# A change to a kernel

A Trainium2 kernel in raw Bass for eight cores. Each change is traced through the code before it is run; then its result is given, and at the end why.

## The inputs

The reference program's inputs, by name, type and shape, before any split over the cores:

~~~text
x: float32 [4, 512, 512]
ctx_1024: float32 [4, 512, 256]
g_xattn: float32 [2]
g_ffn: float32 [2]
L0_xattn_Wq: float32 [128, 256]
L0_xattn_bq: float32 [128]
L0_xattn_Wk: float32 [128, 256]
L0_xattn_bk: float32 [128]
L0_ffn_w_gate_up: float32 [4096, 512]
L0_ffn_w_down: float32 [512, 2048]
L1_xattn_Wq: float32 [512, 2048]
L1_xattn_Wk: float32 [256, 2048]
L1_xattn_Wv: float32 [256, 2048]
L1_xattn_Wo: float32 [2048, 512]
L1_xattn_gq: float32 [128]
L1_xattn_gk: float32 [128]
L1_ffn_gate_w: float32 [512, 8]
L1_ffn_w1: float32 [8, 512, 256]
L1_ffn_b1: float32 [8, 256]
L1_ffn_w2: float32 [8, 256, 512]
L1_ffn_b2: float32 [8, 512]
L1_ffn_shared_w1: float32 [512, 512]
L1_ffn_shared_b1: float32 [512]
L1_ffn_shared_w2: float32 [512, 512]
L1_ffn_shared_b2: float32 [512]
~~~

## The kernel

This version passes the check below. Parts that the changes do not touch are left out, as marked.

~~~python
from contextlib import ExitStack
import numpy as np
from concourse import mybir
F32 = mybir.dt.float32
F32R = mybir.dt.float32r
ALU = mybir.AluOpType
ACT = mybir.ActivationFunctionType
AX_X = mybir.AxisListType.X
CORES = 8
P = 128
B, S, D = 4, 512, 512
N = B * S // CORES
HALVES = S // N
T = N // P
SC = S // P
DC = D // P
CC = 256 // P
INTER = 2048
GCOLS = 256
IC = GCOLS // P
SWIGLU_GROUPS = INTER // GCOLS
H, HD = 16, 128
PAIRS = H // 2
QUADS = H // 4
E = 8
EXPERT_GROUPS = E + 2
EPS = 1e-5
B2_ROWS = 64 + E + 1
TILE = 1024
COL_BQ, COL_BK, COL_GQ, COL_GK, COL_B1 = 4, 5, 6, 7, 8
NCOL = COL_B1 + EXPERT_GROUPS * IC
RAW_SLOTS, RING = 3, 4
WARM_UP, KEEP_WARM = 9, (7, 1)
SWIGLU_FILL = {
# ... lines 35 to 43 left out
SWIGLU_ORDER = []
# ... lines 45 to 47 left out
EVAC_ORDER = []
# ... lines 49 to 62 left out
HEAD_FILL = [("V", 0, t) for t in range(4)] + [("V", 1, t) for t in range(4)] + [("K", 0, 0), ("K", 0, 1)]
HEAD_BANKS = [0, 1, 2, 3, 0, 1, 2, 3, 0, 1]
GAP_FILL = [("V", 2, t) for t in range(4)] + [("V", 3, t) for t in range(4)]
KV_TASKS = [x for x in HEAD_FILL + SWIGLU_ORDER + GAP_FILL if x[0] in ("K", "KT", "V")]
GAP_BANKS = [2, 3, 6, 7] + [2, 3, 6, 7, 3, 6, 0, 1]
KV_BANK = HEAD_BANKS + [2 + n % 2 for n in range(len(KV_TASKS) - len(HEAD_BANKS) - len(GAP_BANKS))] + GAP_BANKS
OUT_FIRST = {h: [(h - 1, t) for t in range(T)] for h in range(1, H)}
for _h, _late in ((9, []), (10, []), (11, []), (12, []), (13, [(8, 1), (9, 1)]), (14, [(10, 1)]), (15, [(11, 1)])):
    OUT_FIRST[_h] = [(_h - 1, 0)] + _late
OUT_EARLY, OUT_LAST = [(13, 1)], [(12, 1), (15, 0), (14, 1), (15, 1)]
OUT_ORDER = [x for h in range(1, H - 1) for x in OUT_FIRST[h]] + OUT_EARLY + OUT_FIRST[H - 1] + OUT_LAST
QUERY_LEAD = 3
FIRST_RELEASES = {h: [("Wq", h // 2 + 1)] for h in range(1, 12, 2)}
SECOND_RELEASES = {h: [("Wo", h // 2 - 1)] for h in range(3, 10, 2)}
FIRST_RELEASES[14] = [("Wo", 4), ("Wq", 7)]
SECOND_RELEASES[15] = [("Wo", 5)]
ATTENTION_TILES = [("Wq", 1)] + [x for p in range(2, PAIRS) for x in (("Wq", p), ("Wo", p - 2))] + [
    ("Wo", PAIRS - 2), ("Wo", PAIRS - 1)]
EXPERT_TILES = [("w1", 0)] + [x for g in range(1, EXPERT_GROUPS) for x in (("w1", g), ("w2", g - 1))] + [
    ("w2", EXPERT_GROUPS - 1)]
LAST_PARTS = [(t, slice(0, D)) for t in range(T - 1)] + [(T - 1, slice(n * D // 2, (n + 1) * D // 2)) for n in range(2)]
SWIGLU_TILES = [(x[0], x[1]) for x in SWIGLU_ORDER if x[0] in "gud" or (x[0] in ("K", "V") and x[2] == 3)]
TILES = [("V", 0), ("V", 1), ("K", 0)] + [x for x in SWIGLU_TILES if x != ("K", 0)] + [("V", 2), ("Wq", 0), ("V", 3)] + ATTENTION_TILES + EXPERT_TILES
TILE_AT = {tile: i for i, tile in enumerate(TILES)}
LO_ON_VECTOR = [tile[0] in ("g", "d", "w2") and tile != ("g", 0) or tile in (("V", 1), ("K", 1), ("K", 2), ("V", 2), ("u", 1)) for tile in TILES]
def lo_count(i):
    return LO_ON_VECTOR[:i + 1].count(LO_ON_VECTOR[i])
def wo_count(h, t):
    return OUT_ORDER.index((h, t)) + 1
def kv_at(task):
    return KV_TASKS.index(task)
def kv_done(n):
    return KV_BANK[:n + 1].count(KV_BANK[n])
def kv_count(kind, task):
    return [x[0] for x in KV_TASKS[:kv_at(task) + 1]].count(kind)
def three(nc, out, a_hi, a_lo, b_hi, b_lo, first, last):
    nc.tensor.matmul(out, a_hi, b_hi, start=first, stop=False)
    nc.tensor.matmul(out, a_hi, b_lo, start=False, stop=False)
    return nc.tensor.matmul(out, a_lo, b_hi, start=False, stop=last)
def expert_parts(g):
    return LAST_PARTS if g == EXPERT_GROUPS - 1 else [(t, slice(0, D)) for t in range(T)]
def f32(ap):
    return ap.bitcast(F32)
def build(nc, x_in, ctx_in, wa_in, wkv_in, wb_in, wc_in, wd_in, cols_in, gate_in, b2_in, out):
    ctx = ExitStack()
    with ctx:
        def sb(name, shape, dt=F32):
            return ctx.enter_context(nc.sbuf_tensor(name, shape, dt))
        def sem(name):
            return ctx.enter_context(nc.semaphore(name))
        X = sb("X", [P, T, D])
        XN = sb("XN", [P, T, D])
        P32 = XN
        RAW = sb("RAW", [P, RAW_SLOTS, TILE])
        SQ = sb("SQ", [P, 4 * (HD + 1)])
        SQ_K = SQ[:, :].rearrange("p (h d) -> p h d", h=4)
        IDENT = sb("IDENT", [P, P])
        COLS = sb("COLS", [P, NCOL])
        GATE_RAW = sb("GATE_RAW", [P, DC, E])
        B2_RAW = sb("B2_RAW", [B2_ROWS, D])
        TRI = sb("TRI", [P, E, E])
        TG = sb("TG", [P, 4])
        GQK = sb("GQK", [P, 1])
        ONE = sb("ONE", [P, 2])
        WARM = sb("WARM", [P, 2])
        ST = sb("ST", [P, T, 6])
        MV = sb("MV", [P, T, 2])
        VE = sb("VE", [P, T])
        RSTD = sb("RSTD", [P, T])
        SHIFT = sb("SHIFT", [P, T])
        NHALF = sb("NHALF", [P, 4 * SC])
        NMAX = sb("NMAX", [P, SC])
        SUMS = sb("SUMS", [P, SC])
        RSUM = sb("RSUM", [P, SC])
        NB = sb("NB", [P, T])
        SSK = sb("SSK", [P, SC, 4])
        RK = sb("RK", [P, SC, 4])
        VQ = sb("VQ", [P, 2 * T])
        SQ_Q = sb("SQ_Q", [P, 2, HD + 1])
        RQ = sb("RQ", [P, 2, 2, T])
        XTh = sb("XTh", [P, DC, N], F32R)
        XTl = sb("XTl", [P, DC, N], F32R)
        W_hi = sb("W_hi", [P, RING, TILE], F32R)
        W_lo = sb("W_lo", [P, RING, TILE], F32R)
        CP = sb("CTX_OR_PROBS", [P, 2, TILE], F32R)
        QH = sb("HIDDEN_OR_QUERIES", [P, 2, 512], F32R)
        KT = sb("KT", [P, H * 2 * S], F32R)
        V012 = sb("V012", [P, 3, 2, SC, 512], F32R)
        with nc.sbuf_tensor("WORK", [P, 4096], F32) as WORK:
            pass
        V3 = sb("V3", [P, 2, SC, 512], F32R)
        PS = ctx.enter_context(nc.psum_tensor("PS", [P, 8, 512], F32))
# ... lines 155 to 157 left out
        def keys(h):
            return KT[:, 2 * S * h:2 * S * h + S], KT[:, 2 * S * h + S:2 * S * (h + 1)]
        def values(q):
            v = V012[:, q] if q < 3 else V3
            return v[:, 0], v[:, 1]
# ... lines 163 to 171 left out
        kv_mm = sem("kv_mm")
        kv_free = {bank: sem(f"kv_free{bank}") for bank in (0, 1, 2, 3, 6, 7)}
# ... lines 174 to 179 left out
        q_mm, q_cp, q_pow, q_sq, qt_mm, q_hi, q_lo, vq, rq, s_mm, c_max, c_nb, c_exp, c_rsum, c_nrm, c_t_mm, c_t_hi, c_t_lo = (
            sem("c_" + n) for n in ("q_mm", "q_cp", "q_pow", "q_sq", "qt_mm", "q_hi", "q_lo", "vq", "rq", "s_mm", "max", "nb", "exp", "rsum", "nrm",
                                    "t_mm", "t_hi", "t_lo"))
        pv_mm, o_hi, o_lo, wo_mm, c_acc = (sem("c_" + n) for n in ("pv_mm", "o_hi", "o_lo", "wo_mm", "acc"))
        gate_ld, b2_zero, gate_hi, gate_lo, b2_hi, b2_lo, tri = (
            sem("d_" + n) for n in ("gate_ld", "b2_zero", "gate_hi", "gate_lo", "b2_hi", "b2_lo", "tri"))
        lgt_mm, lgt, lg_mm, lg, gate_exp, gate_step, gates, gt_mm, gt_hi, gt_lo = (
            sem("d_" + n) for n in ("lgt_mm", "lgt", "lg_mm", "lg", "gate_exp", "gate_step", "gates", "gt_mm", "gt_hi", "gt_lo"))
        e1_mm, e32, e_hi, e_lo, e2_mm, d_acc, stored = (
            sem("d_" + n) for n in ("e1_mm", "e32", "e_hi", "e_lo", "e2_mm", "acc", "stored"))
        def tile_source(tile):
            kind, k = tile
            if kind in ("K", "V"):
                return wkv_in[k, "KV".index(kind)]
            if kind in ("g", "u", "d"):
                return wb_in[k, "gud".index(kind)]
            if kind in ("Wq", "Wo"):
                return wc_in[k, ("Wq", "Wo").index(kind)]
            return wd_in[k, ("w1", "w2").index(kind)]
        def tile_done(tile):
            kind, k = tile
            return {"K": (kv_mm, 0), "V": (kv_mm, 0), "g": (g_mm, k + 1), "u": (u_mm, k + 1), "d": (d_mm, T * (k + 1)),
                    "Wq": (q_mm, 2 * k + 2), "Wo": (wo_mm, max(wo_count(2 * k + j, t) for j in range(2) for t in range(T)) if kind == "Wo" else 0), "w1": (e1_mm, IC * (k + 1)),
                    "w2": (e2_mm, T * (k + 1))}[kind] if kind not in ("K", "V") else (kv_mm, kv_at((kind, k, 3)) + 1)
        def raw_of(i):
            slot = (i + 2) % RAW_SLOTS
            return slot, (i + 2) // RAW_SLOTS + (slot > 0)
        def parts(tile):
            slot = TILE_AT[tile] % RING
            return W_hi[:, slot, :], W_lo[:, slot, :]
        def wait_tile(pe, tile):
            i = TILE_AT[tile]
            pe.wait_ge(w_lo[LO_ON_VECTOR[i]], lo_count(i))
        def tile_hi(act, i):
            slot, loads = raw_of(i)
            act.wait_ge(raw_ld[slot], 16 * loads)
            if i >= RING:
                act.wait_ge(*tile_done(TILES[i - RING]))
            nc.scalar.activation(W_hi[:, i % RING, :], RAW[:, slot, :], ACT.Copy).then_inc(w_hi, 1)
        def tile_lo(eng, ops, i):
            eng.wait_ge(w_hi, i + 1)
            ops.tensor_tensor(W_lo[:, i % RING, :], RAW[:, raw_of(i)[0], :], f32(W_hi[:, i % RING, :]),
                              ALU.subtract).then_inc(w_lo[LO_ON_VECTOR[i]], 1)
        def lo_after(eng, ops, tile):
            i = TILE_AT[tile] + RING
            if i < len(TILES) and LO_ON_VECTOR[i] == (ops is nc.vector):
                tile_lo(eng, ops, i)
        def tile_after(act, tile):
            i = TILE_AT[tile] + RING
            if i < len(TILES):
                tile_hi(act, i)
        MIX_BANK = 4
        LN_BANKS = [[2, 3], [6, 7], [4, 5], [4, 5]]
        HALF_BANKS = [5, 6]
        def ln_stats(dve, k, t):
            nc.vector.bn_stats(ST[:, t, :], X[:, t, :]).then_inc(ln_stat, 1)
            dve.wait_ge(ln_stat, T * k + t + 1)
            nc.vector.bn_aggr(MV[:, t, :], ST[:, t, :]).then_inc(ln_mv, 1)
        def ln_rsqrt(pool, k, t):
            pool.wait_ge(ln_mv, T * k + t + 1)
            nc.gpsimd.tensor_scalar(VE[:, t:t + 1], MV[:, t, 1:2], EPS, None, ALU.add).then_inc(ln_ve, 1)
            pool.wait_ge(ln_ve, T * k + t + 1)
            nc.gpsimd.tensor_tensor(RSTD[:, t:t + 1], VE[:, t:t + 1], NHALF[:, 0:1], ALU.pow).then_inc(ln_rstd, 1)
        def ln_minus_mean(pool, k, t):
            pool.wait_ge(ln_rstd, T * k + t + 1)
            nc.gpsimd.tensor_scalar(SHIFT[:, t:t + 1], MV[:, t, 0:1], RSTD[:, t:t + 1], -1.0, ALU.mult,
                                    ALU.mult).then_inc(ln_shift, 1)
        def ln_scale_scalar(act, t, shifts):
            act.wait_ge(ln_shift, shifts)
            nc.scalar.activation(XN[:, t, :], X[:, t, :], ACT.Identity, bias=SHIFT[:, t:t + 1],
                                 scale=RSTD[:, t:t + 1]).then_inc(ln_xn, 1)
        def ln_scale(dve, k, t):
            dve.wait_ge(ln_rstd, T * k + t + 1)
            nc.vector.tensor_scalar(XN[:, t, :], X[:, t, :], MV[:, t, 0:1], RSTD[:, t:t + 1], ALU.subtract,
                                    ALU.mult).then_inc(ln_xn, 1)
        def ln_transpose(pe, k, t):
            pe.wait_ge(ln_xn, T * k + t + 1)
            for c in range(DC):
                last = nc.tensor.transpose(PS[:, LN_BANKS[k][t], c * P:(c + 1) * P], XN[:, t, c * P:(c + 1) * P], IDENT[:, :])
            last.then_inc(ln_tr, 1)
        def ln_tile(k, t):
            rows = slice(t * P, (t + 1) * P)
            return PS[:, LN_BANKS[k][t], :].rearrange("p (c n) -> p c n", c=DC), XTh[:, :, rows], XTl[:, :, rows]
        def ln_hi_part(act, k, t):
            bank, hi, _ = ln_tile(k, t)
            act.wait_ge(ln_tr, T * k + t + 1)
            nc.scalar.activation(hi, bank, ACT.Copy).then_inc(ln_hi, 1)
        def ln_lo_part(dve, k, t):
            bank, hi, lo = ln_tile(k, t)
            dve.wait_ge(ln_hi, T * k + t + 1)
            nc.vector.tensor_tensor(lo, bank, f32(hi), ALU.subtract).then_inc(ln_lo, 1)
        def kv_products(pe, task, which):
# ... lines 272 to 274 left out
            for k in which:
# ... lines 276 to 278 left out
                    pe.wait_ge(w_hi, TILE_AT[(kind, q)] + 1)
                x, w = ((CTh, wh), (CTl, wh), (CTh, wl))[k]
                for c in range(CC):
                    last = nc.tensor.matmul(PS[:, KV_BANK[kv_at(task)], :], x[:, c, rows], w[:, c * 512:(c + 1) * 512],
                                            start=c == 0 and k == 0, stop=c == CC - 1 and k == 2)
            return last
        def ln_scale_half(dve, n):
            part = slice(n * 2 * P, (n + 1) * 2 * P)
            dve.wait_ge(ln_rstd, T * 4)
            nc.vector.tensor_scalar(XN[:, 1, part], X[:, 1, part], MV[:, 1, 0:1], RSTD[:, 1:2], ALU.subtract,
                                    ALU.mult).then_inc(ln_xn, 1)
        def ln_transpose_half(pe, n):
            pe.wait_ge(ln_xn, T * 3 + 2 + n)
            for c in (2 * n, 2 * n + 1):
                last = nc.tensor.transpose(PS[:, HALF_BANKS[n], c * P:(c + 1) * P], XN[:, 1, c * P:(c + 1) * P], IDENT[:, :])
            last.then_inc(ln_tr, 1)
        def ln_half(n):
            cs, rows = slice(2 * n, 2 * n + 2), slice(P, 2 * P)
            bank = PS[:, HALF_BANKS[n], :].rearrange("p (c n) -> p c n", c=DC)
            return bank[:, cs], XTh[:, cs, rows], XTl[:, cs, rows]
        def ln_hi_half(act, n):
            bank, hi, _ = ln_half(n)
            act.wait_ge(ln_tr, T * 3 + 2 + n)
            nc.scalar.activation(hi, bank, ACT.Copy).then_inc(ln_hi, 1)
        def ln_lo_half(dve, n):
            bank, hi, lo = ln_half(n)
            dve.wait_ge(ln_hi, T * 3 + 2 + n)
            nc.vector.tensor_tensor(lo, bank, f32(hi), ALU.subtract).then_inc(ln_lo, 1)
        def kv_tensor(pe, task):
            kind, q, t = task
            n = kv_at(task)
            bank = KV_BANK[n]
            if task in (("V", 0, 2), ("V", 0, 3)):
                pe.wait_ge(a_qk_lo, 3)
            if task in (("V", 1, 2), ("V", 1, 3)):
                pe.wait_ge(ln_lo, t - 1)
            if kv_done(n) > 1:
                pe.wait_ge(kv_free[bank], kv_done(n) - 1)
            if kind == "KT":
                for c in range(SC):
                    pe.wait_ge(k_norm, SC * q + c + 1)
                    last = nc.tensor.transpose(PS[:, bank, c * P:(c + 1) * P], K32[:, c, t * HD:(t + 1) * HD], IDENT[:, :])
            else:
                kv_products(pe, task, (0, 1))
                last = kv_products(pe, task, (2,))
            last.then_inc(kv_mm, 1)
        def kv_scalar(act, task):
            kind, q, t = task
            n = kv_at(task)
            act.wait_ge(kv_mm, n + 1)
            bank = PS[:, KV_BANK[n], :]
            if kind == "K":
                nc.scalar.activation(K32[:, t, :], bank, ACT.Copy).then_inc(kv_free[KV_BANK[n]], 1)
            elif kind == "KT":
                nc.scalar.activation(keys(4 * q + t)[0], bank, ACT.Copy, scale=GQK[:, 0:1]).then_inc(kt_hi, 1)
            else:
                nc.scalar.activation(values(q)[0][:, t, :], bank, ACT.Copy).then_inc(v_hi, 1)
        def k_square(act, q, t):
            at = kv_at(("K", q, t))
            act.wait_ge(kv_free[KV_BANK[at]], kv_done(at))
            if q or t:
                act.wait_ge(k_sum, SC * q + t)
            nc.scalar.activation(SQ_K[:, :, 0:HD], K32[:, t, :].rearrange("p (h d) -> p h d", h=4), ACT.Square).then_inc(k_pow, 1)
        def kv_vector(dve, task):
            kind, q, t = task
            n = kv_at(task)
            bank = PS[:, KV_BANK[n], :]
            if kind == "K":
                dve.wait_ge(k_pow, SC * q + t + 1)
                if q:
                    dve.wait_ge(k_rms, SC * (q - 1) + t + 1)
                if q == 0 and t == 0:
                    dve.wait_ge(k_eps, 1)
                nc.vector.tensor_reduce(SSK[:, t, :], SQ_K[:, :, :], AX_X, ALU.add).then_inc(k_sum, 1)
            elif kind == "KT":
                kh, kl = keys(4 * q + t)
                dve.wait_ge(kt_hi, kv_count("KT", task))
                nc.vector.scalar_tensor_tensor(kl, bank, GQK[:, 0:1], f32(kh), ALU.mult, ALU.subtract).then_inc(
                    kv_free[KV_BANK[n]], 1)
            else:
                vh, vl = values(q)
                dve.wait_ge(v_hi, kv_count("V", task))
                nc.vector.tensor_tensor(vl[:, t, :], bank, f32(vh[:, t, :]), ALU.subtract).then_inc(kv_free[KV_BANK[n]], 1)
        def k_scale(pool, q, t):
            n = SC * q + t + 1
            pool.wait_ge(k_sum, n)
            nc.gpsimd.tensor_tensor(RK[:, t, :], SSK[:, t, :], NHALF[:, 0:4], ALU.pow).then_inc(k_rms, 1)
            pool.wait_ge(k_rms, n)
            k = K32[:, t, :].rearrange("p (h d) -> p h d", h=4)
            nc.gpsimd.tensor_tensor(k, k, RK[:, t, :].unsqueeze(2).to_broadcast([P, 4, HD]), ALU.mult).then_inc(k_norm, 1)
        AP32 = WORK[:, 0:2048].rearrange("p (t n) -> p t n", t=SC)
        APTh = KT[:, 8192:10240].rearrange("p (c m) -> p c m", c=SC)
# ... lines 371 to 375 left out
        SIL = WORK[:, 0:512]
        Hh, Hl = (QH[:, k, :].rearrange("p (i n) -> p i n", i=IC) for k in range(2))
        Qh, Ql = (QH[:, k, :].rearrange("p (h n) -> p h n", h=2) for k in range(2))
        def head_parts(h):
            at = 2 * S * h
            return KT[:, at:at + N], KT[:, at + N:at + 2 * N]
        EH = [[KT[:, 2048 * s + 512 * k:2048 * s + 512 * (k + 1)].rearrange("p (i n) -> p i n", i=IC) for k in range(2)]
# ... lines 383 to 386 left out
        def expert_bank(g, n):
            return E2_BANK[g % 2] + n if n < T else E2_BANK[1 - g % 2]
        BIAS = [COLS[:, COL_BQ:COL_BQ + 1], COLS[:, COL_BK:COL_BK + 1]]
        QK_PARTS = [(0, slice(0, S), 2), (1, slice(0, S // 2), 3), (1, slice(S // 2, S), 0)]
        GATE_BANK, UP_BANK = [6, 4], [7, 5]
        Q_BANK, O_BANK, S_BANK, T_BANK = 2, 3, 4, 6
        LG_BANK, GT_BANK, E1_BANK, E2_BANK = 0, 1, [2, 3], [4, 6]
        E32 = [PS[:, bank, :] for bank in E1_BANK]
        Q32 = SQ
        LOG = SQ[:, 0:16].rearrange("p (t e) -> p t e", t=T)
        RANK = SQ[:, 16:32].rearrange("p (t e) -> p t e", t=T)
        GATES = SQ[:, 192:384].rearrange("p (t k e) -> p t k e", t=T, k=3)
        GS = SQ[:, 50:66].rearrange("p (t e) -> p t e", t=T)
        LGT = SQ[0:E, 128:128 + N]
        LMAX, GSUM = SQ[:, 66:68], SQ[:, 68:70]
        CMP, CEQ = (SQ[:, 192 + 128 * k:320 + 128 * k].rearrange("p (t e j) -> p t e j", t=T, e=E) for k in range(2))
        def load_context(eng, c):
            eng.dma_start(RAW[:, 0, c * S:(c + 1) * S], ctx_in[:, c * S:(c + 1) * S]).then_inc(ctx_ld[c], 16)
        with nc.Block() as block:
            @block.sync
            def _(sp):
# ... lines 408 to 412 left out
                for i, tile in enumerate(TILES):
                    if i == 1:
                        sp.dma_start(X[:, 0, :], x_in[0:P, :]).then_inc(x_ld[0], 16)
                        sp.wait_ge(ctx_lo, CC)
                    if i == 2:
                        sp.dma_start(X[:, 1, :], x_in[P:2 * P, :]).then_inc(x_ld[1], 16)
                        sp.wait_ge(wa_lo, 1)
                    if i >= RAW_SLOTS:
                        sp.wait_ge(w_lo[LO_ON_VECTOR[i - RAW_SLOTS]], lo_count(i - RAW_SLOTS))
                    sp.dma_start(RAW[:, raw_of(i)[0], :], tile_source(tile)).then_inc(raw_ld[raw_of(i)[0]], 16)
                    if tile == ("Wq", 0):
                        sp.dma_start(GATE_RAW[:, :, :], gate_in).then_inc(gate_ld, 16)
                        sp.wait_ge(b2_zero, 1)
                        for k in range(3):
                            sp.dma_start(B2_RAW[32 * k:32 * k + E + 1, :], b2_in).then_inc(gate_ld, 16)
                for n, (t, part) in enumerate(LAST_PARTS):
                    sp.wait_ge(d_acc, T * (EXPERT_GROUPS - 1) + n + 1)
# ... lines 430 to 432 left out
            def _(pool):
                nc.gpsimd.memset(IDENT[:, :], 0.0).then_inc(setup, 1)
                pool.wait_ge(setup, 1)
                nc.gpsimd.affine_select(out=IDENT[:, :], in_=IDENT[:, :], compare_op=ALU.not_equal, fill=1.0,
                                        base=0, pattern=[[-1, P]], channel_multiplier=1).then_inc(setup, 1)
                nc.gpsimd.memset(ONE[:, :], 1.0).then_inc(setup, 1)
                nc.gpsimd.memset(NHALF[:, :], -0.5).then_inc(setup, 1)
                pool.wait_ge(setup, 4)
                nc.gpsimd.memset(SQ_K[:, :, HD:HD + 1], HD * EPS).then_inc(k_eps, 1)
                nc.gpsimd.memset(SQ_Q[:, :, HD:HD + 1], HD * EPS).then_inc(vq, 1)
                nc.gpsimd.memset(B2_RAW[:, :], 0.0).then_inc(b2_zero, 1)
                nc.gpsimd.memset(TRI[:, :, :], 1.0).then_inc(tri, 1)
                pool.wait_ge(tri, 1)
                nc.gpsimd.affine_select(out=TRI[:, :, :], in_=TRI[:, :, :], compare_op=ALU.is_gt, fill=0.0, base=0,
                                        pattern=[[1, E], [-1, E]], channel_multiplier=0).then_inc(tri, 1)
                def tile_after(tile):
                    lo_after(pool, nc.gpsimd, tile)
                def query_rms(p):
                    pool.wait_ge(q_sq, T * (p + 1))
                    if p >= 2:
                        pool.wait_ge(c_exp, T * 2 * (p - 1))
                    nc.gpsimd.tensor_tensor(RQ[:, p % 2].rearrange("p h t -> p (h t)"), VQ[:, :], NHALF[:, 0:2 * T],
                                            ALU.pow).then_inc(rq, 1)
# ... lines 456 to 469 left out
                for kind, *which in EVAC_ORDER:
                    if kind == "K":
                        k_scale(pool, *which)
                    elif kind == "split":
                        if which[0] == ("d", SWIGLU_GROUPS - 2):
                            for t in range(T):
                                ln_rsqrt(pool, 2, t)
                            pool.wait_ge(ln_xn, T * 3)
                        tile_after(which[0])
                tile_after(("V", 2))
                query_rms(0)
                tile_after(("Wq", 0))
                tile_after(("V", 3))
                for h in range(H):
                    if h % 2 and h + 1 < H:
                        query_rms((h + 1) // 2)
# ... lines 486 to 490 left out
                tile_after(("Wo", PAIRS - 2))
                tile_after(("Wo", PAIRS - 1))
# ... lines 493 to 495 left out
            def _(act):
                load_context(act, 0)
                for c in range(CC):
                    act.wait_ge(ctx_ld[c], 16)
                    nc.scalar.activation(CTh[:, c, :], RAW[:, 0, c * S:(c + 1) * S], ACT.Copy).then_inc(ctx_hi, 1)
                act.wait_ge(cols_ld, 16)
                nc.scalar.activation(TG[:, :], COLS[:, 0:4], ACT.Tanh).then_inc(tanh_done, 1)
# ... lines 503 to 506 left out
                def attention_exp(t):
                    act.wait_ge(a_max, t + 1)
                    nc.scalar.activation(AP32[:, t, :], PS[:, 4 + t, :], ACT.Exp, bias=NMAX[:, t:t + 1],
                                         accum_out=SUMS[:, t:t + 1]).then_inc(a_exp, 1)
                def attention_hi(c):
                    act.wait_ge(a_t_mm, c + 1)
                    nc.scalar.activation(APTh[:, c, :], PS[:, 4 + c, :], ACT.Copy).then_inc(a_t_hi, 1)
                attention_exp(0)
                attention_exp(1)
# ... lines 516 to 545 left out
                def hidden_hi(g):
                    act.wait_ge(h32, g + 1)
                    if g:
                        act.wait_ge(d_mm, T * g)
                    nc.scalar.activation(QH[:, 0, :], PS[:, UP_BANK[g % 2], :], ACT.Copy).then_inc(h_hi, 1)
                for block_ in EVAC_ORDER:
                    kind, g = block_[:2]
# ... lines 553 to 569 left out
                def copy_queries(p, t):
                    act.wait_ge(q_mm, T * p + t + 1)
                    if p:
                        act.wait_ge(qt_mm, p)
                    pair = slice(t * 2 * HD, (t + 1) * 2 * HD)
                    nc.scalar.activation(Q32[:, pair], PS[:, Q_BANK, pair], ACT.Copy).then_inc(q_cp, 1)
                def square_queries(p, t):
                    act.wait_ge(q_cp, T * p + t + 1)
                    if p or t:
                        act.wait_ge(q_sq, T * p + t)
                    pair = slice(t * 2 * HD, (t + 1) * 2 * HD)
                    nc.scalar.activation(SQ_Q[:, :, 0:HD], Q32[:, pair].rearrange("p (j d) -> p j d", j=2), ACT.Square).then_inc(q_pow, 1)
                def split_queries(p):
                    act.wait_ge(qt_mm, p + 1)
                    if p:
                        act.wait_ge(s_mm, T * 2 * p)
                    nc.scalar.activation(QH[:, 0, :], PS[:, Q_BANK, :], ACT.Copy).then_inc(q_hi, 1)
                def exps(h, t):
                    act.wait_ge(c_nb, T * h + t + 1)
                    nc.scalar.activation(PS[:, S_BANK + t, :], PS[:, S_BANK + t, :], ACT.Exp, bias=NB[:, t:t + 1],
                                         scale=RQ[:, h // 2 % 2, h % 2, t:t + 1],
                                         accum_out=SUMS[:, t:t + 1]).then_inc(c_exp, 1)
                def head_hi(h):
                    act.wait_ge(pv_mm, h + 1)
                    nc.scalar.activation(head_parts(h)[0], PS[:, O_BANK, 0:N], ACT.Copy).then_inc(o_hi, 1)
                for task in GAP_FILL[:3]:
                    kv_scalar(act, task)
# ... lines 597 to 607 left out
                kv_scalar(act, GAP_FILL[6])
                exps(0, 0)
                exps(0, 1)
                kv_scalar(act, GAP_FILL[7])
                copy_queries(1, 0)
                square_queries(1, 0)
                for h in range(H):
                    if h:
                        head_hi(h - 1)
                    for j in range(2):
                        act.wait_ge(c_t_mm, 2 * h + j + 1)
                        if h and j == 0:
                            act.wait_ge(pv_mm, h)
                        nc.scalar.activation(CP[:, 0, 512 * j:512 * (j + 1)], PS[:, T_BANK + j, :], ACT.Copy).then_inc(c_t_hi, 1)
                    for tile in FIRST_RELEASES.get(h, []):
                        tile_after(act, tile)
# ... lines 624 to 630 left out
                    if h + 1 < H:
                        exps(h + 1, 1)
                    if h == 0:
                        copy_queries(1, 1)
                        square_queries(1, 1)
                    if h + QUERY_LEAD < H and h % 2:
                        copy_queries((h + QUERY_LEAD) // 2, 0)
                        square_queries((h + QUERY_LEAD) // 2, 0)
                    for tile in SECOND_RELEASES.get(h, []):
                        tile_after(act, tile)
                    if h % 2 == 0 and h + 2 < H:
                        split_queries(h // 2 + 1)
                    if h == 0:
                        tile_after(act, ("V", 3))
                    if h == 8:
                        act.wait_ge(gate_ld, 64)
                        act.wait_ge(s_mm, T * 7)
                        nc.scalar.activation(GWh, GATE_RAW[:, :, :], ACT.Copy).then_inc(gate_hi, 1)
                        nc.scalar.activation(B2, B2_RAW[:, :], ACT.Copy).then_inc(b2_hi, 1)
                head_hi(H - 1)
                act.wait_ge(warm, 2)
                nc.scalar.activation(WARM[:, 0:1], ONE[:, 0:1], ACT.Gelu).then_inc(warm, 1)
                tile_after(act, ("Wo", PAIRS - 2))
                def expert_hi(g):
                    act.wait_ge(e32, IC * (g + 1))
                    if g >= 2:
                        act.wait_ge(e2_mm, T * (g - 1))
                    nc.scalar.activation(EH[g % 2][0].rearrange("p i n -> p (i n)"), E32[g % 2], ACT.Copy).then_inc(e_hi, 1)
                ln_scale_scalar(act, 0, 3)
                ln_hi_part(act, 3, 0)
                for n in range(2):
                    ln_hi_half(act, n)
                tile_after(act, ("Wo", PAIRS - 1))
# ... lines 664 to 685 left out
            def _(dve):
# ... lines 687 to 702 left out
                def attention_max(t):
                    dve.wait_ge(a_e_mm, t + 1)
                    nc.vector.tensor_reduce(NMAX[:, t:t + 1], PS[:, 4 + t, :], AX_X, ALU.max, negate=True).then_inc(a_max, 1)
                def attention_norm(t):
                    dve.wait_ge(a_exp, t + 1)
                    nc.vector.reciprocal(RSUM[:, t:t + 1], SUMS[:, t:t + 1]).then_inc(a_rsum, 1)
                    dve.wait_ge(a_rsum, t + 1)
                    nc.vector.tensor_scalar(AP32[:, t, :], AP32[:, t, :], RSUM[:, t:t + 1], None, ALU.mult).then_inc(a_nrm, 1)
                def attention_lo(c):
                    dve.wait_ge(a_t_hi, c + 1)
                    nc.vector.tensor_tensor(APTl[:, c, :], PS[:, 4 + c, :], f32(APTh[:, c, :]), ALU.subtract).then_inc(a_t_lo, 1)
# ... lines 714 to 732 left out
                def residual(t, done, value, gate, acc, bank=0):
                    dve.wait_ge(done, value)
                    nc.vector.scalar_tensor_tensor(X[:, t, :], PS[:, bank + t, :], TG[:, gate:gate + 1], X[:, t, :], ALU.mult,
                                                   ALU.add).then_inc(acc, 1)
# ... lines 737 to 755 left out
                def hidden_lo(g):
                    dve.wait_ge(h_hi, g + 1)
                    nc.vector.tensor_tensor(QH[:, 1, :], PS[:, UP_BANK[g % 2], :], f32(QH[:, 0, :]), ALU.subtract).then_inc(h_lo, 1)
# ... lines 759 to 791 left out
                def query_sums(p, t):
                    n = T * p + t
                    dve.wait_ge(q_pow, n + 1)
                    if p and t == 0:
                        dve.wait_ge(rq, p)
                    if n == 0:
                        dve.wait_ge(vq, 1)
                    nc.vector.tensor_reduce(VQ.rearrange("p (j t) -> p t j", j=2)[:, t, :], SQ_Q[:, :, :], AX_X,
                                            ALU.add).then_inc(q_sq, 1)
                def queries_lo(p):
                    dve.wait_ge(q_hi, p + 1)
                    nc.vector.tensor_tensor(QH[:, 1, :], PS[:, Q_BANK, :], f32(QH[:, 0, :]), ALU.subtract).then_inc(q_lo, 1)
                def maximum(h, t):
                    n = T * h + t + 1
                    dve.wait_ge(s_mm, n)
                    nc.vector.tensor_reduce(NMAX[:, t:t + 1], PS[:, S_BANK + t, :], AX_X, ALU.max, negate=True).then_inc(c_max, 1)
                    dve.wait_ge(c_max, n)
                    if t == 0:
                        dve.wait_ge(rq, h // 2 + 1)
                    if h:
                        dve.wait_ge(c_exp, n - T)
                    nc.vector.tensor_scalar(NB[:, t:t + 1], NMAX[:, t:t + 1], RQ[:, h // 2 % 2, h % 2, t:t + 1], None,
                                            ALU.mult).then_inc(c_nb, 1)
                def normalise(h):
                    for t in range(T):
                        n = T * h + t + 1
                        dve.wait_ge(c_exp, n)
                        nc.vector.reciprocal(RSUM[:, t:t + 1], SUMS[:, t:t + 1]).then_inc(c_rsum, 1)
                        dve.wait_ge(c_rsum, n)
                        if h and t == 0:
                            dve.wait_ge(c_t_mm, 2 * h)
                        nc.vector.tensor_scalar(P32[:, t, :], PS[:, S_BANK + t, :], RSUM[:, t:t + 1], None, ALU.mult).then_inc(c_nrm, 1)
                def probs_lo(h, j):
                    half = slice(512 * j, 512 * (j + 1))
                    dve.wait_ge(c_t_hi, 2 * h + j + 1)
                    nc.vector.tensor_tensor(CP[:, 1, half], PS[:, T_BANK + j, :], f32(CP[:, 0, half]),
                                            ALU.subtract).then_inc(c_t_lo, 1)
                def head_lo(h):
                    dve.wait_ge(o_hi, h + 1)
                    hi, lo = head_parts(h)
                    nc.vector.tensor_tensor(lo, PS[:, O_BANK, 0:N], f32(hi), ALU.subtract).then_inc(o_lo, 1)
                query_sums(0, 0)
                kv_vector(dve, GAP_FILL[4])
# ... lines 835 to 838 left out
                    maximum(0, t)
                normalise(0)
                kv_vector(dve, GAP_FILL[6])
                kv_vector(dve, GAP_FILL[7])
                query_sums(1, 0)
                for h in range(H):
                    if h:
                        head_lo(h - 1)
                    probs_lo(h, 0)
                    if h == 0:
                        probs_lo(0, 1)
                    if h + 1 < H:
# ... lines 851 to 853 left out
                        probs_lo(h, 1)
                    if h + 1 < H:
                        normalise(h + 1)
                    if h + QUERY_LEAD < H:
                        query_sums((h + QUERY_LEAD) // 2, (h + 1) % 2)
                    if h % 2 == 0 and h + 2 < H:
                        queries_lo(h // 2 + 1)
                    if h == 8:
                        dve.wait_ge(gate_hi, 1)
                        nc.vector.tensor_tensor(GWl, GATE_RAW[:, :, :], f32(GWh), ALU.subtract).then_inc(gate_lo, 1)
                        dve.wait_ge(b2_hi, 1)
                        nc.vector.tensor_tensor(B2[B2_LO], B2_RAW[B2_LO, :], f32(B2[B2_LO]), ALU.subtract).then_inc(b2_lo, 1)
                head_lo(H - 1)
                for t in range(T):
# ... lines 868 to 878 left out
                def step(ins):
                    steps[0] += 1
                    ins.then_inc(gate_step, 1)
                    dve.wait_ge(gate_step, steps[0])
# ... lines 883 to 896 left out
                def gate_weights():
                    dve.wait_ge(gate_exp, 1)
                    step(nc.vector.tensor_tensor(RANK, LOG, RANK, ALU.mult))
                    step(nc.vector.memset(GATES, 0.0))
                    step(nc.vector.tensor_reduce(GSUM, RANK, AX_X, ALU.add))
                    step(nc.vector.reciprocal(LMAX, GSUM))
                    nc.vector.memset(GATES[:, :, :, E:E + 1], 1.0)
                    thrice = [P, T, 3, E]
                    step(nc.vector.tensor_tensor(GATES[:, :, :, 0:E], RANK.unsqueeze(2).to_broadcast(thrice),
                                                 LMAX.unsqueeze(2).unsqueeze(3).to_broadcast(thrice), ALU.mult))
                    step(nc.vector.tensor_scalar(GS, GATES[:, :, 0, 0:E], TG[:, 3:4], None, ALU.mult))
                    nc.vector.tensor_copy(GSUM, LMAX).then_inc(gates, 1)
                def expert_lo(g):
                    dve.wait_ge(e_hi, g + 1)
                    nc.vector.tensor_tensor(EH[g % 2][1].rearrange("p i n -> p (i n)"), E32[g % 2],
                                            f32(EH[g % 2][0].rearrange("p i n -> p (i n)")), ALU.subtract).then_inc(e_lo, 1)
                def add_expert(g):
                    for n, (t, part) in enumerate(expert_parts(g)):
                        dve.wait_ge(e2_mm, T * g + n + 1)
                        if g:
                            dve.wait_ge(d_acc, T * (g - 1) + t + 1)
                        gate = TG[:, 3:4] if g in (0, EXPERT_GROUPS - 1) else GS[:, t, g - 1:g]
                        nc.vector.scalar_tensor_tensor(X[:, t, part], PS[:, expert_bank(g, n), part], gate, X[:, t, part],
                                                       ALU.mult, ALU.add).then_inc(d_acc, 1)
# ... lines 921 to 935 left out
            def _(pe):
                def keep_warm(products, bank):
                    for _ in range(products):
                        nc.tensor.matmul(PS[:, bank, 0:P], IDENT[:, :], IDENT[:, :], start=True, stop=True)
# ... lines 940 to 1001 left out
                for block_ in SWIGLU_ORDER:
# ... lines 1003 to 1017 left out
                    if g >= 2:
                        pe.wait_ge(silu if kind == "g" else h_lo, g - 1)
                    bank = (GATE_BANK if kind == "g" else UP_BANK)[g % 2]
                    for i in range(IC):
                        for c in range(DC):
                            w = slice(c * GCOLS + i * P, c * GCOLS + (i + 1) * P)
                            last = three(nc, PS[:, bank, i * N:(i + 1) * N], wh[:, w], wl[:, w], XTh[:, c, :], XTl[:, c, :],
                                         c == 0, c == DC - 1)
                    last.then_inc(g_mm if kind == "g" else u_mm, 1)
                def queries(p, t):
                    if t:
                        pe.wait_ge(q_cp, T * p + t)
                    elif p:
                        pe.wait_ge(q_lo, p)
                    wait_tile(pe, ("Wq", p))
                    wh, wl = parts(("Wq", p))
                    rows = slice(t * P, (t + 1) * P)
                    for c in range(DC):
                        w = slice(c * 2 * HD, (c + 1) * 2 * HD)
                        last = three(nc, PS[:, Q_BANK, t * 2 * HD:(t + 1) * 2 * HD], XTh[:, c, rows], XTl[:, c, rows], wh[:, w],
                                     wl[:, w], c == 0, c == DC - 1)
                    last.then_inc(q_mm, 1)
                def queries_t(p):
                    pe.wait_ge(q_cp, T * (p + 1))
                    for j in range(2):
                        for t in range(T):
                            last = nc.tensor.transpose(PS[:, Q_BANK, j * N + t * P:j * N + (t + 1) * P],
                                                       Q32[:, (2 * t + j) * HD:(2 * t + j + 1) * HD], IDENT[:, :])
                    last.then_inc(qt_mm, 1)
                def scores(h):
                    kh, kl = keys(h)
                    pe.wait_ge(q_lo, h // 2 + 1)
                    for t in range(T):
                        if h:
                            pe.wait_ge(c_nrm, T * (h - 1) + t + 1)
                        rows = slice(t * P, (t + 1) * P)
                        three(nc, PS[:, S_BANK + t, :], Qh[:, h % 2, rows], Ql[:, h % 2, rows], kh, kl, True, True).then_inc(s_mm, 1)
                def probs_t(h):
                    for j in range(2):
                        if h:
                            pe.wait_ge(c_t_lo, 2 * (h - 1) + j + 1)
                        for c in range(2):
                            for t in range(T):
                                if j == 0:
                                    pe.wait_ge(c_nrm, T * h + t + 1)
                                last = nc.tensor.transpose(PS[:, T_BANK + j, c * N + t * P:c * N + (t + 1) * P],
                                                           P32[:, t, (2 * j + c) * P:(2 * j + c + 1) * P], IDENT[:, :])
                        last.then_inc(c_t_mm, 1)
                def heads_out(h):
                    vh, vl = values(h // 4)
                    d = slice(h % 4 * HD, (h % 4 + 1) * HD)
                    if h:
                        pe.wait_ge(o_lo, h)
                    else:
                        pe.wait_ge(kv_free[O_BANK], KV_BANK.count(O_BANK))
                    for c in range(SC):
                        pe.wait_ge(c_t_lo, 2 * h + c // 2 + 1)
                        last = three(nc, PS[:, O_BANK, 0:N], vh[:, c, d], vl[:, c, d], PTh[:, c, :], PTl[:, c, :], c == 0,
                                     c == SC - 1)
                    last.then_inc(pv_mm, 1)
                def out_product(h, t):
                    wait_tile(pe, ("Wo", h // 2))
                    wh, wl = parts(("Wo", h // 2))
                    w = slice(h % 2 * D, (h % 2 + 1) * D)
                    pe.wait_ge(o_lo, h + 1)
                    if h == 0:
                        pe.wait_ge(kv_free[t], KV_BANK.count(t))
                    rows = slice(t * P, (t + 1) * P)
                    hi, lo = head_parts(h)
                    three(nc, PS[:, t, :], hi[:, rows], lo[:, rows], wh[:, w], wl[:, w], h == 0, h == H - 1).then_inc(wo_mm, 1)
                for task in GAP_FILL[:3]:
                    kv_tensor(pe, task)
                for t in range(T):
                    ln_transpose(pe, 2, t)
                kv_tensor(pe, GAP_FILL[3])
                pe.wait_ge(kv_free[Q_BANK], KV_BANK.count(Q_BANK))
                for t in range(T):
                    pe.wait_ge(ln_lo, T * 2 + t + 1)
# ... lines 1096 to 1098 left out
                pe.wait_ge(b_acc, T)
                kv_tensor(pe, GAP_FILL[6])
                scores(0)
                kv_tensor(pe, GAP_FILL[7])
                queries(1, 0)
                for bank in (T_BANK, T_BANK + 1):
                    pe.wait_ge(kv_free[bank], KV_BANK.count(bank))
                for h in range(H):
                    if h == H - 1:
                        for product in OUT_EARLY:
                            out_product(*product)
                    probs_t(h)
                    if h + 1 < H:
                        scores(h + 1)
                    if h + QUERY_LEAD < H:
                        queries((h + QUERY_LEAD) // 2, (h + 1) % 2)
                    for product in OUT_FIRST.get(h, []):
                        out_product(*product)
                    if h == 0:
                        heads_out(0)
                    if h % 2 == 0 and h + 2 < H:
                        queries_t(h // 2 + 1)
                    if h:
                        heads_out(h)
                for product in OUT_LAST:
                    out_product(*product)
                def expert_in(g):
                    wait_tile(pe, ("w1", g))
                    if g >= 2:
                        pe.wait_ge(e_lo, g - 1)
                    wh, wl = parts(("w1", g))
                    for i in range(IC):
                        for c in range(DC):
                            w = slice(c * GCOLS + i * P, c * GCOLS + (i + 1) * P)
                            last = three(nc, PS[:, E1_BANK[g % 2], i * N:(i + 1) * N], wh[:, w], wl[:, w], XTh[:, c, :],
                                         XTl[:, c, :], c == 0, c == DC - 1)
                        last.then_inc(e1_mm, 1)
# ... lines 1136 to 1205 left out
    def chunks(w, n):
        return w.reshape(n, P, -1).transpose(1, 0, 2).reshape(P, -1)
# ... lines 1208 to 1232 left out
def kernel(**inputs):
    import concourse.bacc as bacc
    from concourse.bass_utils import run_bass_kernel_spmd
    nc = bacc.Bacc("TRN2", target_bir_lowering=False, num_devices=CORES)
    cores = layout(inputs)
    args = [nc.dram_tensor(k, v.shape, mybir.dt.from_np(v.dtype), kind="ExternalInput").ap() for k, v in cores[0].items()]
    out = nc.dram_tensor("out", (N, D), F32, kind="ExternalOutput").ap()
    build(nc, *args, out)
    results = run_bass_kernel_spmd(nc, cores, core_ids=list(range(CORES))).results
    return np.concatenate([r["out"] for r in results]).reshape(B, S, D)
~~~

## The check

Each version is built for the chip and then run in the instruction-level simulator with its race detector on. The run must end, and the outputs must be finite and agree with the reference within bounds. A version can fail by a data race, a semaphore race, a deadlock, NaN or inf, wrong values, a read of memory that it has not written, or a refusal by the build. The simulator fills memory that was never written with NaN and refuses most reads of bytes that still belong to an earlier tile.

## Change 1, to the kernel above

~~~diff
--- before.py
+++ after.py
@@ -391,6 +391,8 @@
         GATE_BANK, UP_BANK = [6, 4], [7, 5]
         Q_BANK, O_BANK, S_BANK, T_BANK = 2, 3, 4, 6
         LG_BANK, GT_BANK, E1_BANK, E2_BANK = 0, 1, [2, 3], [4, 6]
+        def query_bank(p, t):
+            return O_BANK if (p, t) == (1, 1) else Q_BANK
         E32 = [PS[:, bank, :] for bank in E1_BANK]
         Q32 = SQ
         LOG = SQ[:, 0:16].rearrange("p (t e) -> p t e", t=T)
@@ -572,7 +574,7 @@
                     if p:
                         act.wait_ge(qt_mm, p)
                     pair = slice(t * 2 * HD, (t + 1) * 2 * HD)
-                    nc.scalar.activation(Q32[:, pair], PS[:, Q_BANK, pair], ACT.Copy).then_inc(q_cp, 1)
+                    nc.scalar.activation(Q32[:, pair], PS[:, query_bank(p, t), pair], ACT.Copy).then_inc(q_cp, 1)
                 def square_queries(p, t):
                     act.wait_ge(q_cp, T * p + t + 1)
                     if p or t:
@@ -608,9 +610,9 @@
                 kv_scalar(act, GAP_FILL[6])
                 exps(0, 0)
                 exps(0, 1)
-                kv_scalar(act, GAP_FILL[7])
                 copy_queries(1, 0)
                 square_queries(1, 0)
+                copy_queries(1, 1)
                 for h in range(H):
                     if h:
                         head_hi(h - 1)
@@ -631,14 +633,15 @@
                     if h + 1 < H:
                         exps(h + 1, 1)
                     if h == 0:
-                        copy_queries(1, 1)
+                        split_queries(1)
                         square_queries(1, 1)
+                        kv_scalar(act, GAP_FILL[7])
                     if h + QUERY_LEAD < H and h % 2:
                         copy_queries((h + QUERY_LEAD) // 2, 0)
                         square_queries((h + QUERY_LEAD) // 2, 0)
                     for tile in SECOND_RELEASES.get(h, []):
                         tile_after(act, tile)
-                    if h % 2 == 0 and h + 2 < H:
+                    if h and h % 2 == 0 and h + 2 < H:
                         split_queries(h // 2 + 1)
                     if h == 0:
                         tile_after(act, ("V", 3))
@@ -839,11 +842,12 @@
                     maximum(0, t)
                 normalise(0)
                 kv_vector(dve, GAP_FILL[6])
-                kv_vector(dve, GAP_FILL[7])
                 query_sums(1, 0)
                 for h in range(H):
                     if h:
                         head_lo(h - 1)
+                    if h == 1:
+                        kv_vector(dve, GAP_FILL[7])
                     probs_lo(h, 0)
                     if h == 0:
                         probs_lo(0, 1)
@@ -854,9 +858,11 @@
                         probs_lo(h, 1)
                     if h + 1 < H:
                         normalise(h + 1)
+                    if h == 0:
+                        queries_lo(1)
                     if h + QUERY_LEAD < H:
                         query_sums((h + QUERY_LEAD) // 2, (h + 1) % 2)
-                    if h % 2 == 0 and h + 2 < H:
+                    if h and h % 2 == 0 and h + 2 < H:
                         queries_lo(h // 2 + 1)
                     if h == 8:
                         dve.wait_ge(gate_hi, 1)
@@ -1025,7 +1031,10 @@
                                          c == 0, c == DC - 1)
                     last.then_inc(g_mm if kind == "g" else u_mm, 1)
                 def queries(p, t):
-                    if t:
+                    bank = query_bank(p, t)
+                    if bank == O_BANK:
+                        pe.wait_ge(kv_free[O_BANK], KV_BANK.count(O_BANK))
+                    elif t:
                         pe.wait_ge(q_cp, T * p + t)
                     elif p:
                         pe.wait_ge(q_lo, p)
@@ -1034,7 +1043,7 @@
                     rows = slice(t * P, (t + 1) * P)
                     for c in range(DC):
                         w = slice(c * 2 * HD, (c + 1) * 2 * HD)
-                        last = three(nc, PS[:, Q_BANK, t * 2 * HD:(t + 1) * 2 * HD], XTh[:, c, rows], XTl[:, c, rows], wh[:, w],
+                        last = three(nc, PS[:, bank, t * 2 * HD:(t + 1) * 2 * HD], XTh[:, c, rows], XTl[:, c, rows], wh[:, w],
                                      wl[:, w], c == 0, c == DC - 1)
                     last.then_inc(q_mm, 1)
                 def queries_t(p):
@@ -1069,7 +1078,7 @@
                     if h:
                         pe.wait_ge(o_lo, h)
                     else:
-                        pe.wait_ge(kv_free[O_BANK], KV_BANK.count(O_BANK))
+                        pe.wait_ge(q_cp, 2 * T)
                     for c in range(SC):
                         pe.wait_ge(c_t_lo, 2 * h + c // 2 + 1)
                         last = three(nc, PS[:, O_BANK, 0:N], vh[:, c, d], vl[:, c, d], PTh[:, c, :], PTl[:, c, :], c == 0,
@@ -1099,8 +1108,8 @@
                 pe.wait_ge(b_acc, T)
                 kv_tensor(pe, GAP_FILL[6])
                 scores(0)
-                kv_tensor(pe, GAP_FILL[7])
                 queries(1, 0)
+                queries(1, 1)
                 for bank in (T_BANK, T_BANK + 1):
                     pe.wait_ge(kv_free[bank], KV_BANK.count(bank))
                 for h in range(H):
@@ -1110,13 +1119,15 @@
                     probs_t(h)
                     if h + 1 < H:
                         scores(h + 1)
-                    if h + QUERY_LEAD < H:
+                    if h and h + QUERY_LEAD < H:
                         queries((h + QUERY_LEAD) // 2, (h + 1) % 2)
                     for product in OUT_FIRST.get(h, []):
                         out_product(*product)
                     if h == 0:
+                        queries_t(1)
+                        kv_tensor(pe, GAP_FILL[7])
                         heads_out(0)
-                    if h % 2 == 0 and h + 2 < H:
+                    if h and h % 2 == 0 and h + 2 < H:
                         queries_t(h // 2 + 1)
                     if h:
                         heads_out(h)
~~~

### Trace

1. Hunks in order.
- `query_bank(p, t)`: new helper; O_BANK (3) for (1, 1), else Q_BANK (2).
- `copy_queries`: source bank from the helper; Q32, q_cp.
- ACT before the head loop: `kv_scalar(act, GAP_FILL[7])` removed, `copy_queries(1, 1)` added.
- ACT at h == 0: `split_queries(1)`, `square_queries(1, 1)`, then `kv_scalar` of GAP_FILL[7]. The later `split_queries` is limited to h > 0.
- DVE: `kv_vector` of GAP_FILL[7] moves to h == 1 after `head_lo(0)`. `queries_lo(1)` moves before `query_sums(1, 1)`.
- PE `queries`: bank from the helper, waiting on kv_free[3] for bank 3.
- `heads_out(0)`: waits on q_cp >= 4 instead of kv_free[3].
- PE before the loop: GAP_FILL[7] removed, `queries(1, 1)` added. At h == 0: `queries_t(1)`, `kv_tensor(pe, GAP_FILL[7])`, `heads_out(0)`.

2. Bank numbers. The last eight entries of GAP_BANKS are 2, 3, 6, 7, 3, 6, 0, 1, so GAP_FILL[4] uses bank 3, GAP_FILL[6] bank 0 and GAP_FILL[7], which is ("V", 3, 3), bank 1. Scores use 4 and 5, transposed probabilities 6 and 7.

3. Can `queries(1, 1)` overwrite V data in bank 3? It runs `pe.wait_ge(kv_free[O_BANK], KV_BANK.count(O_BANK))`. The last increment belongs to GAP_FILL[4], whose `kv_vector` the DVE issues before the scores work. That wait closes it. Columns 256:512 of bank 3 are written and `copy_queries(1, 1)` reads the same `pair` there.

4. Can `heads_out(0)` write bank 3 before that copy is done? `pe.wait_ge(q_cp, 2 * T)` needs 4. The increments are (0,0), (0,1), (1,0), (1,1), all from ACT, so the fourth is the bank-3 copy. The former kv_free[3] wait was already passed on PE by `queries(1, 1)`. Closed. `queries_t(1)` also waits q_cp >= 4, covering its reads of both Q32 halves and its overwrite of bank 2.

5. Is Q32 safe? `copy_queries(1, 1)` waits qt_mm >= 1, so `queries_t(0)` has read it. `square_queries(1, 0)`, earlier on ACT, waits q_sq >= 2, so both squares of pair 0 are finished. `square_queries(1, 1)` waits q_cp >= 4 and q_sq >= 3, the latter from `query_sums(1, 0)` before the DVE loop. Closed.

6. Is QH safe with the earlier `split_queries(1)`? It waits qt_mm >= 2 and s_mm >= 4, so scores of heads 0 and 1 have read Qh and Ql. `queries_lo(1)` waits q_hi >= 2, which follows. `scores(2)` waits q_lo >= 2, as does `queries(2, 0)` before reusing bank 2. Closed.

7. Is there a wait cycle? PE at h = 0 runs `probs_t(0)`, `scores(1)`, `queries_t(1)`, GAP_FILL[7], `heads_out(0)`. ACT splits the queries, squares, waits kv_mm for GAP_FILL[7], then at the end of h = 0 releases tile ("V", 3). DVE runs `queries_lo(1)` and `query_sums(1, 1)`, in the same order as ACT's split and square. At h = 1, `head_lo(0)` needs o_hi 1 from pv_mm 1, which PE gives after GAP_FILL[7]. Then `kv_vector` gives kv_free[1], which `out_product(0, 1)` awaits later on PE. Pool's `tile_after(("V", 3))` waits for the w_hi that ACT gives at the end of h = 0, before `query_rms(1)`, needed only from `maximum(2, 0)`. No cycle in the printed lines.

8. Are V3's bytes and its consumers safe? `values(3)` is first read by `heads_out(12)`. DVE subtracts before the kv_free[1] increment awaited by `out_product(0, 1)`, so PE is ordered behind it long before h = 12. The weight slot is held: `tile_hi` for ("Wq", 3) waits on `tile_done(("V", 3))`, kv_mm at `kv_at(("V", 3, 3)) + 1`. Closed.

9. What else does the moved `kv_tensor(pe, GAP_FILL[7])` read? `kv_products` multiplies `x, w = ((CTh, wh), (CTl, wh), (CTh, wl))[k]` with `x[:, c, rows]`, rows for t = 3. CTh holds the context: ACT copies RAW into `CTh[:, c, :]` at the start. The views' definitions are left out, but the allocation is `CP = sb("CTX_OR_PROBS", [P, 2, TILE], F32R)`: 2 × 1024 columns, exactly the hi and lo of CC × S = 2 × 512. Its name says that context and probabilities share these bytes.

10. When do probabilities overwrite them? ACT at h = 0 does `act.wait_ge(c_t_mm, 2 * h + j + 1)` and writes `CP[:, 0, 512 * j:512 * (j + 1)]`; for j = 0 and 1 this needs c_t_mm of 1 and 2. For h = 0 the extra pv_mm wait is skipped. DVE's `probs_lo(0, j)` then writes `CP[:, 1, half]` after c_t_hi. Together the four writes cover all of CP.

11. Did anything order the last context read before them? Before the change GAP_FILL[7] preceded `probs_t(0)` on PE. The Trainium skill's tensor-engine page states that matmuls start and complete in program order, so c_t_mm 1 meant the context had been read. Now the product comes after `probs_t(0)`. The ACT copies need only c_t_mm and wait on no kv_mm; ACT's kv_mm wait for GAP_FILL[7] comes after its CP copies.

12. Could the product be ordered the other way, behind the writes? Before it PE waits c_nrm (normalise of head 0), q_lo >= 1, q_cp >= 4 (the fourth copy precedes the ACT loop), kv_free[1] from bank 1's earlier task, and weight-tile counts for ("V", 3). None follows c_t_hi or c_t_lo of head 0. The c_t_lo waits are in `heads_out(0)`, after the product. So PE's read of CP and the ACT and DVE writes are unordered both ways. Even if ordered behind the writes, the context would be gone and rows 384:512 of V for quad 3 would be built from probabilities.

13. Weighing: bank 3, Q32, QH and the waits hold. The fault is the delayed V product reading the context in CP while head 0's probabilities are written there with no semaphore between. The race detector should meet this first; wrong values would be the result behind it. The forecast is a data race on CP. The remaining doubt is the left-out definition of CTh and CTl.

Verdict before the run: it fails with a data race (chance of passing: 4 in 100).

### Result

The version failed with a data race.

~~~text
RaceCondition: Single-core race (core 0)
WRITE(CTX_OR_PROBS) without proper synchronization with prior op READ(CTX_OR_PROBS) which is PE instruction #914, but this WRITE is only synchronized with PE instructions through #895.
Prior Instruction I-3421 :  PE Matmult wait:S[w_lo_pool]>=13 out=[dt.float32@PS_set+512:[[4096, 128], [1, 512]]] in=[dt.float32r@W_lo_set:[[4096, 128], [1, 512]], dt.float32r@CTX_OR_PROBS_set+384:[[2048, 128], [1, 128]]] start_tensor_calc=False stop_tensor_calc=False tile_size=(128, 128) tile_position=(0, 0) 
Current Instruction I-787 : ACT Activation wait:S[c_t_mm]>=1 out=[dt.float32r@CTX_OR_PROBS_set:[[2048, 128], [1, 512]]] in=[dt.float32@PS_set+3072:[[4096, 128], [1, 512]], 0, 1, 0] func=ActivationFunctionType.Copy  update:S[c_t_hi]++1
~~~

## Trying a fix

Steps 9 to 13 found this fault: PE #914, the ("V", 3, 3) product, reads CTX_OR_PROBS, while ACT's write waits only c_t_mm >= 1, covering PE through #895. The product must precede `probs_t(0)`; its bank-1 evacuation can stay late.

~~~diff
--- before.py
+++ after.py
@@ -1111,4 +1111,5 @@
                 queries(1, 0)
                 queries(1, 1)
+                kv_tensor(pe, GAP_FILL[7])
                 for bank in (T_BANK, T_BANK + 1):
                     pe.wait_ge(kv_free[bank], KV_BANK.count(bank))
@@ -1126,5 +1127,4 @@
                     if h == 0:
                         queries_t(1)
-                        kv_tensor(pe, GAP_FILL[7])
                         heads_out(0)
                     if h and h % 2 == 0 and h + 2 < H:
~~~

With the product ahead of `probs_t(0)`, c_t_mm 1 again covers every context read, and DVE's writes follow through c_t_hi. Bank 1 stays untouched until `out_product(0, 1)`, which waits for kv_free[1], so late evacuation is harmless. The product needs no signal from the head loop, and kv_mm keeps its order. The remaining risk is an alias in left-out lines or a hidden fault in the moved query work; both look small. Chance of passing: 93 in 100.

The patched version passed the check.

The run confirms that this order of PE instructions passes the check; the patched version was not run on a chip. The patch cures the fault: the context is read before `probs_t(0)`. It gives up the product's place behind `queries_t(1)`, but keeps the late evacuation of bank 1 and the early pair-1 queries. The word "must" in the try is too strict: the product could stay behind `probs_t(0)` if ACT's head-0 copy into `CP` waited for `kv_mm` of GAP_FILL[7]; that was not run.

## Why change 1 failed

The rule that decides the case is in the message: a write must be synchronized with the earlier read of the same bytes. Before the change the V product stood ahead of `probs_t(0)` on PE, so the count that let ACT write `CP` also covered the context read.

A chip could be harmed: the Trainium skill's overview calls unsynchronized concurrent access a real hazard, and where the copies land first, rows 384:512 of V for quad 3 would be built from probabilities (not run).

The trace in hindsight. Steps 9 to 12 decided it, and they hold. Step 9 inferred from the allocation's name and size that CTh lies in `CP`, because the views are left out; the message's `CTX_OR_PROBS_set+384` settles that, and confirms that the rows start at 384. The forecast that the detector would speak first, ahead of wrong values, also held. The orders of steps 3 to 6 on bank 3, Q32 and QH are kept in the patched version, which moves only the V product on PE. The pass showed no second fault behind the race.

To carry over. When a product is moved later on one engine, check every input buffer, not only its output bank: if an operand shares bytes with a later phase, find the semaphore that made that phase's writes wait for the read, and see whether it is still raised after the moved read or whether another wait now orders the two.
